# A change to a kernel

A Trainium2 kernel in raw Bass. Each change is traced through the code before it is run; then its result is given, and at the end why.

## The kernel

This version passes the check below. Parts that the changes do not touch are left out, as marked.

~~~python
from contextlib import ExitStack
import numpy as np
import concourse.bass as bass
from concourse import mybir
P = 128
ALU = mybir.AluOpType
ACT = mybir.ActivationFunctionType
F32 = mybir.dt.float32
I32 = mybir.dt.int32
BF16 = mybir.dt.bfloat16
X = mybir.AxisListType.X
DIM = 128
H, DH = 16, 64
PAIRS = H // 2
INNER = H * DH
WIN = 32
KEYS = 2 * WIN
SEQ = 512
NU = SEQ // P
NW = P // WIN
QK_SCALE = 8.0
MAX_LOG_SCALE = float(np.log(1.0 / 0.01))
NORM_FLOOR = 1e-24
EPS = 1e-5
FH = int(DIM * 4 * 2 / 3)
CH = [P, P, FH - 2 * P]
NC = len(CH)
ONES_ROW = 96
NEG = -1e30
RS = 11
RS_POOL = 12
TILES = H * NU
def build(nc, x_in, consts, a_logit, a_bout, a_wqk, a_wv, a_wo, l_wqk, l_wv, l_wo, l_scale, l_w1, l_w2, l_small, out):
    NB = x_in.shape[0]
    L = l_w1.shape[0]
    NBLK = NB * NU
    x_dram = x_in.rearrange("b (k p) d -> p (b k) d", p=P)
    out_dram = out.rearrange("b (k p) d -> b p k d", p=P)
    with ExitStack() as ctx:
        def sb(name, shape, dt=F32):
            return ctx.enter_context(nc.sbuf_tensor(name, shape, dt))
        credits = {}
        def sem(name, credit=0):
            s = ctx.enter_context(nc.semaphore(name))
            credits[name] = (s, credit)
            return s
        def at(name, n):
            return n + credits[name][1]
        x = sb("x", [P, NBLK * DIM])
        acc = sb("acc", [P, NBLK * DIM])
        xin = sb("xin", [P, 2, DIM])
        xsT = sb("xsT", [P, WIN + SEQ + 1])
        xdup = sb("xdup", [P, NW, 2, KEYS])
        xw = sb("xw", [P, NU, NW, DIM])
        qk = sb("qk", [P, 2 * INNER])
        sq = sb("sq", [P, 2 * INNER])
        t12 = sb("t12", [P, 4 * INNER])
        qn = sb("qn", [P, 2 * INNER])
        qT = sb("qT", [P, PAIRS, P])
        kpad = sb("kpad", [P, H, WIN + SEQ])
        es = sb("es", [P, INNER])
        pn = sb("pn", [P, INNER])
        pT = sb("pT", [P, PAIRS, P])
        y = sb("y", [P, H, P])
        wqk = sb("wqk", [P, 2 * INNER])
        wv = sb("wv", [P, PAIRS, DIM])
        wo = sb("wo", [P, PAIRS, DIM])
        mh = sb("mh", [P, H, DIM])
        cst = sb("cst", [P, P + 2 * KEYS])
        tab = sb("tab", [P, 2, NU, 2, DH])
        tabl = sb("tabl", [P, 2, NU, 2, DH])
        qks = sb("qks", [P, 2, DH])
        mask = sb("mask", [P, 2, H // 2, KEYS], BF16)
        identb = sb("identb", [P, P], BF16)
        onesd = sb("onesd", [P, P])
        ss = sb("ss", [P, 2 * H])
        c15 = sb("c15", [P, 2 * H])
        rn = sb("rn", [P, 2 * H])
        rt = sb("rt", [P, 2 * H])
        mx = sb("mx", [P, H])
        den = sb("den", [P, H])
        rden = sb("rden", [P, H])
        sc = sb("sc", [P, H])
        boutb = sb("boutb", [P, DIM])
        st = sb("st", [P, NU, 6])
        agg = sb("agg", [P, NU, 2])
        mv = sb("mv", [P, NBLK, 2])
        av = sb("av", [P, NBLK])
        rstd = sb("rstd", [P, NBLK])
        artmp = sb("artmp", [P, NBLK])
        ass = sb("ass", [P, 2, 2 * H])
        arn = sb("arn", [P, 2, 2 * H])
        art = sb("art", [P, 2, 2 * H])
        amx = sb("amx", [P, 4])
        anm = sb("anm", [P, 4])
        aden = sb("aden", [P, 4])
        ardn = sb("ardn", [P, 4])
        w1 = sb("w1", [P, 2 * FH])
        w1s = sb("w1s", [P, 2 * FH])
        w2 = sb("w2", [P, NC, DIM])
        sm = sb("sm", [P, 2 + 2 * NC])
        b1s = sb("b1s", [P, 2 * NC])
        fh = sb("fh", [P, NC, SEQ])
        ident = cst[:, 0:P]
        t1 = t12[:, 0:2 * INNER]
        t2 = t12[:, 2 * INNER:4 * INNER]
        kflat = kpad[:].rearrange("p h c -> p (h c)")
        qTA = kflat[:, 0:PAIRS * SEQ].rearrange("p (h c) -> p h c", h=PAIRS)
        kTA = kflat[:, PAIRS * SEQ:2 * PAIRS * SEQ].rearrange("p (h c) -> p h c", h=PAIRS)
        pTA = t12[:].rearrange("p (s k q) -> p s k q", s=2, k=NU)
        eA = es[:].rearrange("p (s k) -> p s k", s=2)
        yA = y[:].rearrange("p h c -> p (h c)")
        xnb = pn[:, 0:SEQ]
        qkA, sqA = (qk[:], t1), (sq[:], t2)
        qnA = (qn[:], xw[:].rearrange("p u w d -> p (u w d)"))
        xnT = xsT[:, WIN:WIN + SEQ]
        fin = qk[:, 0:SEQ]
        fT = qk[:, SEQ:2 * SEQ]
        fdg = qk[:, 2 * SEQ:3 * SEQ]
        fd = sq[:, 0:SEQ]
        fsq = sq[:, SEQ:2 * SEQ]
        fxn = sq[:, 2 * SEQ:3 * SEQ]
        fg = t12[:, 0:2 * SEQ].rearrange("p (s c) -> p s c", s=2)
        ps = ctx.enter_context(nc.psum_tensor("ps", [P, 8 * 512], F32))
        def bank(n, w=1):
            return ps[:, 512 * n:512 * (n + w)]
        pool0, pool1, pool2, pool3 = bank(0, 2), bank(2, 2), bank(4, 2), bank(6, 2)
        ps_out, ps_x = bank(6), bank(7)
        sbank = (0, 1, 7)
        s_ld = sem("s_ld")
# ... lines 131 to 134 left out
        s_mask = sem("s_mask")
        s_row = sem("s_row")
        s_zero = sem("s_zero")
        s_sc = sem("s_sc")
# ... lines 139 to 200 left out
        l_den = sem("l_den")
        l_rd = sem("l_rd")
        l_p = sem("l_p", 1)
        l_pt = sem("l_pt", 1)
        l_pT = sem("l_pT")
        l_y0 = sem("l_y0")
        l_y1 = sem("l_y1")
        l_y0sb = sem("l_y0sb", 1)
        l_y1sb = sem("l_y1sb", 3)
        l_o = sem("l_o", 1)
        l_x = sem("l_x", 1)
        f_w = sem("f_w")
        f_b = sem("f_b")
        f_bs = sem("f_bs")
        f_in = sem("f_in")
        f_xt = sem("f_xt", 1)
        f_T = sem("f_T")
        f_mu = sem("f_mu")
        f_d = sem("f_d")
        f_sq = sem("f_sq")
        f_var = sem("f_var")
        f_dg = sem("f_dg")
        f_bc = sem("f_bc")
        f_xn = sem("f_xn", 1)
        f_u = sem("f_u", 1)
        f_g = sem("f_g")
        f_h = sem("f_h", 2)
        f_o = sem("f_o", 1)
        f_x = sem("f_x", 1)
        s_fin = sem("s_fin")
        s_out = sem("s_out")
        def keys(odd, u):
            rows = slice(odd * DH, (odd + 1) * DH)
            return (kpad[rows].rearrange("p (a s) c -> p a s c", s=2)[:, :, odd, WIN + u * P:WIN + (u + 1) * P],
                    pool1[rows].rearrange("p (h c) -> p h c", h=PAIRS))
        def layer_blocks(eng, l, turn):
            g0 = l * NBLK
            for c in (-3, -2, -1):
                turn(g0, 0, c, False)
            if NB > 1:
                with eng.Fori(0, NB - 1) as b:
                    for c in range(NU):
                        turn(g0 + b * NU, b * NU, c, False)
            for c in range(NU):
                turn(g0 + (NB - 1) * NU, (NB - 1) * NU, c, True)
        def stages(c, last):
            return [c + k >= 0 and (not last or c + k < NU) for k in range(4)]
        def slot(h):
            return h % 2 * PAIRS + h // 2
        def heads(ap, n):
            return ap.rearrange("p (h d) -> p h d", h=n)
        def newton(pool, done, count, root, half, tmp):
            for step in range(RS_POOL):
                to, a, b, op = ((tmp, root, root, ALU.mult), (tmp, tmp, half, ALU.mult),
                                (tmp, c15[:], tmp, ALU.subtract), (root, root, tmp, ALU.mult))[step % 4]
                if step:
                    pool.wait_ge(done, count * RS_POOL + step)
                nc.gpsimd.tensor_tensor(to, a, b, op).then_inc(done, 1)
        def rsqrt(src, dst, tmp, calls, pre, const):
            steps = [0]
            def link(ins):
                steps[0] += 1
                ins.then_inc(s_rs, 1)
                if steps[0] < RS:
                    nc.vector.wait_ge(s_rs, calls * RS + steps[0])
# ... lines 266 to 274 left out
        def _(sp):
# ... lines 276 to 282 left out
            for b in range(NB):
                sp.dma_start(acc[:, b * SEQ:(b + 1) * SEQ].rearrange("p (k d) -> p k d", k=NU),
                             x_dram[:, b * NU:(b + 1) * NU, :]).then_inc(s_ld, 16)
            def attention_weights(wqk_dram, wv_dram, wo_dram):
                sp.dma_start(wqk[:], wqk_dram).then_inc(s_wa, 16)
                sp.dma_start(wv[:].rearrange("p h d -> p (h d)"), wv_dram).then_inc(s_wa, 16)
                sp.dma_start(wo[:].rearrange("p h d -> p (h d)"), wo_dram).then_inc(s_wa, 16)
            def layer_row(ap, l):
                return ap[bass.ds(l, 1)].rearrange("a p n -> (a p) n")
            def layer_attention_weights(l):
                attention_weights(layer_row(l_wqk, l), layer_row(l_wv, l), layer_row(l_wo, l))
            def ffn_weights(l):
                sp.dma_start(w1[:], layer_row(l_w1, l)).then_inc(s_wf, 16)
                sp.dma_start(w2[:].rearrange("p c d -> p (c d)"), layer_row(l_w2, l)).then_inc(s_wf, 16)
                sp.dma_start(sm[:], layer_row(l_small, l)).then_inc(s_wf, 16)
                sp.dma_start(qks[:].rearrange("p a d -> p (a d)"),
                             l_scale[bass.ds(l, 1)].rearrange("a n -> (a n)").partition_broadcast(P)).then_inc(s_wqs, 16)
# ... lines 300 to 304 left out
            if L > 1:
                with sp.Fori(1, L) as l:
                    sp.wait_ge(l_pk, l * NBLK)
                    layer_attention_weights(l)
                    sp.wait_ge(f_x, at("f_x", l * NB))
                    ffn_weights(l)
            with sp.Fori(0, NB) as b:
                sp.wait_ge(s_fin, b + 1)
                sp.dma_start(out_dram[bass.ds(b, 1)].rearrange("b p k d -> p (b k) d"),
                             x[:, bass.ds(b * SEQ, SEQ)].rearrange("p (k d) -> p k d", k=NU)).then_inc(s_out, 16)
            sp.wait_ge(s_out, 16 * NB)
        @block.gpsimd
        def _(pool):
            nc.gpsimd.memset(onesd[:], 1.0 / DIM).then_inc(s_avg, 1)
            nc.gpsimd.memset(c15[:], 1.5).then_inc(s_avg, 1)
            pool.wait_ge(s_avg, 2)
            with pool.Fori(0, NB) as b:
                pool.wait_ge(a_xn, b + 1)
                nc.gpsimd.tensor_copy(x[:, bass.ds(b * SEQ, SEQ)], xnb).then_inc(a_xcp, 1)
                for u in range(NU):
                    g = b * NU + u
# ... lines 326 to 329 left out
            nc.gpsimd.memset(kpad[:], 0.0).then_inc(s_zero, 1)
            def turn(g, lb, c, last):
                has = stages(c, last)
                if has[2]:
                    n = c + 2
# ... lines 335 to 351 left out
        def _(act):
# ... lines 353 to 360 left out
            with act.Fori(0, NB) as b:
# ... lines 362 to 379 left out
                for n in range(TILES + 2 * NU):
# ... lines 381 to 387 left out
                    if 1 <= n <= TILES:
# ... lines 389 to 393 left out
                        act.activation(pTA[:, h % 2, :, qb * P:(qb + 1) * P],
                                       bank(2 + m % 2).rearrange("p (k q) -> p k q", k=NU), ACT.Copy).then_inc(a_ptsb, 1)
                    if n >= 2 * NU and n % NU == 0:
                        h = n // NU - 2
                        act.wait_ge(a_y, b * H + (h + 1))
                        act.activation(yA[:, (h % 2) * SEQ:(h % 2 + 1) * SEQ], bank(4 + h % 2), ACT.Copy).then_inc(a_ysb, 1)
            def windows(u):
                a = xsT[:, u * P:u * P + KEYS]
                return bass.AP(a.tensor, a.offset, [list(a.ap[0]), [WIN, NW], [1, KEYS]])
            def copy_y(count, odd, done_y, copied, src):
                act.wait_ge(done_y, count)
                act.activation(y[:].rearrange("p (a s) (w q) -> p s w a q", s=2, w=NW)[:, odd],
                               src.rearrange("p (w a q) -> p w a q", w=NW, a=PAIRS), ACT.Copy).then_inc(copied, 1)
            def turn(g, lb, c, last):
                has = stages(c, last)
                if has[3]:
                    n = c + 3
                    act.wait_ge(l_xt, at("l_xt", g + (n - 1)))
                    act.activation(xin[:, n % 2], x[:, bass.ds((lb + n) * DIM, DIM)], ACT.Copy).then_inc(l_xin, 1)
                if has[2]:
                    n = c + 2
# ... lines 415 to 450 left out
                if has[3]:
                    n = c + 3
                    u = n % NU
                    act.wait_ge(l_xt, at("l_xt", g + (n + 1)))
                    act.activation(xsT[0:DH, WIN + u * P:WIN + (u + 1) * P], ps_x[0:DH, 0:P], ACT.Copy)
                    act.activation(xsT[DH:P, WIN + 1 + u * P:WIN + 1 + (u + 1) * P], ps_x[DH:P, 0:P],
                                   ACT.Copy).then_inc(l_xsT, 1)
                    act.wait_ge(l_xsT, g + (n + 1))
# ... lines 459 to 467 left out
            def ffn_in(n, b):
                act.wait_ge(f_xt, at("f_xt", n))
                act.activation(fin, x[:, bass.ds(b * SEQ, SEQ)], ACT.Copy).then_inc(f_in, 1)
            def ffn_copy(n):
                act.wait_ge(f_xt, at("f_xt", n + 1))
                act.activation(fT[0:DH, :], bank(0)[0:DH, :], ACT.Copy)
                act.activation(fT[DH:P, 1:SEQ], bank(0)[DH:P, 0:SEQ - 1], ACT.Copy).then_inc(f_T, 1)
            def ffn_square(n):
                act.wait_ge(f_d, n + 1)
                act.activation(fsq, fd, ACT.Square).then_inc(f_sq, 1)
            def ffn_gelu(n, c):
                act.wait_ge(f_u, at("f_u", n * NC + (c + 1)))
                act.wait_ge(f_h, at("f_h", n * NC + (c - 1)))
                act.activation(fg[0:CH[c], c % 2], bank((5, 7, 5)[c])[0:CH[c], :], ACT.Gelu,
                               bias=b1s[0:CH[c], NC + c:NC + c + 1]).then_inc(f_g, 1)
            act.wait_ge(s_zero, 2)
            act.wait_ge(a_xcp, at("a_xcp", NB))
            with act.Fori(0, L) as l:
                act.wait_ge(f_x, at("f_x", l * NB))
                layer_blocks(act, l, turn)
                act.wait_ge(l_x, at("l_x", (l + 1) * NBLK))
                ffn_in(l * NB, 0)
                act.wait_ge(f_xt, at("f_xt", l * NB + 1))
                act.activation(fT[DH:P, 0:1], xsT[DH:P, 0:1], ACT.Copy)
                ffn_copy(l * NB)
                ffn_in(l * NB + 1, 1)
                ffn_square(l * NB)
                ffn_copy(l * NB + 1)
                ffn_in(l * NB + 2, 2)
                act.wait_ge(f_bs, l + 1)
                def ffn_turn(n, b, ahead):
                    ffn_gelu(n, 0)
                    if ahead >= 1:
                        ffn_square(n + 1)
                    ffn_gelu(n, 1)
                    ffn_gelu(n, 2)
                    if ahead >= 2:
                        ffn_copy(n + 2)
                    if ahead >= 3:
                        ffn_in(n + 3, b + 3)
                with act.Fori(0, NB - 3) as b:
                    ffn_turn(l * NB + b, b, 3)
                for ahead in (2, 1, 0):
                    ffn_turn(l * NB + (NB - 1 - ahead), NB - 1 - ahead, ahead)
        @block.vector
        def _(dve):
            def fold(n):
                dve.wait_ge(s_m, n + 1)
                nc.vector.tensor_copy(mh[:].rearrange("p h d -> p (h d)"), bank(2, 4)).then_inc(s_msb, 1)
            dve.wait_ge(s_ld, 16 * (4 + NB))
            nc.vector.tensor_scalar(sc[:], sc[:], MAX_LOG_SCALE, None, ALU.min).then_inc(s_sc, 1)
            nc.vector.memset(fh[DH:P, NC - 1], 0.0).then_inc(s_row, 1)
            dve.wait_ge(s_row, 1)
            nc.vector.memset(fh[ONES_ROW:ONES_ROW + 1, NC - 1], 1.0).then_inc(s_row, 1)
            fold(0)
            dve.wait_ge(s_sc, 2)
            with dve.Fori(0, NB) as b:
                for u in range(NU):
                    if u == 0:
                        dve.wait_ge(a_mvc, at("a_mvc", b))
                    stat = nc.vector.bn_stats(st[:, u], acc[:, bass.ds(b * SEQ + u * P, P)])
                stat.then_inc(a_st, 1)
                dve.wait_ge(a_st, b + 1)
                nc.vector.memset(rt[:, 0:NU], 0.0)
                for u in range(NU):
                    stat = nc.vector.bn_aggr(agg[:, u], st[:, u])
                stat.then_inc(a_mv, 1)
                dve.wait_ge(a_mv, at("a_mv", b + 1))
                nc.vector.tensor_copy(mv[:, bass.ds(b * NU, NU)], agg[:]).then_inc(a_mvc, 1)
            dve.wait_ge(a_mvc, at("a_mvc", NB))
            rsqrt((mv[:, :, 1], av[:]), rstd[:], artmp[:], 0, ALU.add, EPS)
            dve.wait_ge(s_rs, RS)
            with dve.Fori(0, NB) as b:
                tokens = acc[:, bass.ds(b * SEQ, SEQ)]
                dve.wait_ge(a_xcp, at("a_xcp", b))
                nc.vector.tensor_tensor(heads(xnb, NU), heads(tokens, NU),
                                        mv[:, bass.ds(b * NU, NU), 0:1].to_broadcast([P, NU, DIM]), ALU.subtract).then_inc(a_dev, 1)
                dve.wait_ge(a_dev, b + 1)
                nc.vector.tensor_tensor(heads(xnb, NU), heads(xnb, NU),
                                        rstd[:, bass.ds(b * NU, NU)].unsqueeze(2).to_broadcast([P, NU, DIM]),
                                        ALU.mult).then_inc(a_xn, 1)
                def norms(u):
                    g = b * NU + u
                    half = ass[:, u % 2]
                    dve.wait_ge(a_sq, g + 1)
                    nc.vector.tensor_reduce(half, heads(sqA[u % 2], 2 * H), X, ALU.add).then_inc(a_ss, 1)
                    dve.wait_ge(a_ss, g + 1)
                    nc.vector.tensor_scalar(half, half, NORM_FLOOR, 0.5, ALU.max, ALU.mult).then_inc(a_fl, 1)
                    dve.wait_ge(a_fl, g + 1)
                    nc.vector.tensor_scalar(arn[:, u % 2].bitcast(I32), half.bitcast(I32), -0.5,
                                            float(0x5F3759DF - (1 << 22)), ALU.mult, ALU.add).then_inc(a_gs, 1)
                def normalize(u):
                    g, v = b * NU + u, u % 2
                    dve.wait_ge(a_rs, (g + 1) * RS_POOL)
                    dve.wait_ge(a_t, at("a_t", (g - 1) * 2))
                    nc.vector.tensor_tensor(heads(qnA[v], 2 * H), heads(qkA[v], 2 * H),
                                            arn[:, v].unsqueeze(2).to_broadcast([P, 2 * H, DH]), ALU.mult).then_inc(a_qn, 1)
                for u in range(0, NU, 2):
                    norms(u)
# ... lines 567 to 571 left out
                for n in range(TILES + 1):
                    if n < TILES:
                        h, i = n // NU, n % 4
                        dve.wait_ge(a_s, b * TILES + (n + 1))
                        nc.vector.tensor_reduce(amx[:, i:i + 1], bank(sbank[n % 3]), X, ALU.max).then_inc(a_mx, 1)
                        dve.wait_ge(a_mx, b * TILES + (n + 1))
                        nc.vector.tensor_scalar(anm[:, i:i + 1], amx[:, i:i + 1], sc[:, h:h + 1], -1.0,
# ... lines 579 to 585 left out
                tokens_b = tokens.rearrange("p (k d) -> p k d", k=NU)
                nc.vector.tensor_tensor(tokens_b, tokens_b, boutb[:].unsqueeze(1).to_broadcast([P, NU, DIM]),
                                        ALU.add).then_inc(a_b, 1)
                dve.wait_ge(a_b, b + 1)
                dve.wait_ge(a_o, b + 1)
                nc.vector.tensor_tensor(tokens, tokens, ps_out, ALU.add).then_inc(a_acc, 1)
            FIRST = 1
            def scale_tables(l):
                dve.wait_ge(s_wqs, (l + 1) * 16)
                nc.vector.tensor_tensor(tabl[:, 0].rearrange("p b c d -> p b (c d)"), tab[:, 0].rearrange("p b c d -> p b (c d)"),
                                        qks[:].rearrange("p c d -> p (c d)").unsqueeze(1).to_broadcast([P, NU, 2 * DH]),
                                        ALU.mult)
                for lo, hi in ((0, DH // 2), (DH // 2, 0)):
                    t = nc.vector.tensor_tensor(tabl[:, 1, :, :, lo:lo + DH // 2], tab[:, 1, :, :, lo:lo + DH // 2],
                                                qks[:, :, hi:hi + DH // 2].unsqueeze(1).to_broadcast([P, NU, 2, DH // 2]),
                                                ALU.mult)
                t.then_inc(s_tab, 1)
                dve.wait_ge(s_tab, l + 1)
            def turn(g, lb, c, last):
                has = stages(c, last)
                def odd_keys(n):
                    dve.wait_ge(l_tk, at("l_tk", g + (n + 1)))
                    nc.vector.tensor_copy(*keys(1, n % NU)).then_inc(l_kT2, 1)
                if has[1] and not has[2]:
                    odd_keys(c + 1)
                if has[2]:
                    n = c + 2
                    u = n % NU
                    for i, copied in enumerate((l_q, l_k)):
# ... lines 615 to 619 left out
                        if i == 0:
                            dve.wait_ge(l_qn, at("l_qn", g + n))
                        nc.vector.tensor_tensor(t13, q3, tabl[:, 0, u, i].unsqueeze(1).to_broadcast([P, H, DH]), ALU.mult)
                        for lo, hi in ((0, DH // 2), (DH // 2, 0)):
                            sine = nc.vector.tensor_tensor(
                                t23[:, :, lo:lo + DH // 2], q3[:, :, hi:hi + DH // 2],
                                tabl[:, 1, u, i, lo:lo + DH // 2].unsqueeze(1).to_broadcast([P, H, DH // 2]), ALU.mult)
                        sine.then_inc(l_rp, 1)
                    dve.wait_ge(l_sq, at("l_sq", g + (n + 1)))
# ... lines 629 to 648 left out
                if has[0]:
                    n = c
                    dve.wait_ge(l_o, at("l_o", g + (n + 1)))
                    xb = x[:, bass.ds((lb + n) * DIM, DIM)]
                    nc.vector.tensor_tensor(xb, xb, ps_out[:, 0:DIM], ALU.add).then_inc(l_x, 1)
                if has[2]:
                    n = c + 2
                    dve.wait_ge(l_rs, (g + (n + 1)) * RS_POOL)
                    dve.wait_ge(l_tk, at("l_tk", g + n))
                    nc.vector.tensor_tensor(heads(qn[:], 2 * H), heads(t1, 2 * H),
                                            rn[:].unsqueeze(2).to_broadcast([P, 2 * H, DH]), ALU.mult).then_inc(l_qn, 1)
            def ffn_bias(l):
                dve.wait_ge(s_wf, (l + 1) * 48)
                nc.vector.tensor_scalar(w1s[:], w1[:], sm[:, 0:1], None, ALU.mult).then_inc(f_w, 1)
                dve.wait_ge(f_b, l + 1)
                for half in range(2):
                    c0 = half * NC
                    nc.vector.tensor_tensor(b1s[:, c0:c0 + NC - 1], sm[:, 2 + c0:1 + c0 + NC], bank(1)[:, c0:c0 + NC - 1], ALU.add)
                    last = nc.vector.tensor_tensor(b1s[0:CH[-1], c0 + NC - 1:c0 + NC], sm[0:CH[-1], 1 + c0 + NC:2 + c0 + NC],
                                                   bank(1)[0:CH[-1], c0 + NC - 1:c0 + NC], ALU.add)
                last.then_inc(f_bs, 1)
                dve.wait_ge(f_bs, l + 1)
            def ffn_deviation(n):
                dve.wait_ge(f_mu, n + 1)
                dve.wait_ge(f_xn, at("f_xn", n))
                nc.vector.tensor_tensor(fd, fT, bank(1), ALU.subtract).then_inc(f_d, 1)
            def ffn_rstd(n):
                dve.wait_ge(f_var, n + 1)
                rsqrt((bank(2)[:, 0:NU], ss[:, 0:NU]), rn[:, 0:NU], rt[:, 0:NU], n + FIRST, ALU.add, EPS)
                dve.wait_ge(s_rs, (n + (FIRST + 1)) * RS)
                for k in range(NU):
                    dg = nc.vector.tensor_scalar(fdg[:, k * P:(k + 1) * P], ident, rn[:, k:k + 1], float(DIM),
                                                 ALU.mult, ALU.mult)
                dg.then_inc(f_dg, 1)
            def ffn_norm(n):
                dve.wait_ge(f_bc, n + 1)
                dve.wait_ge(f_u, at("f_u", n * NC))
                nc.vector.tensor_tensor(fxn, fd, bank(3), ALU.mult).then_inc(f_xn, 1)
            def ffn_gate(n, c):
                dve.wait_ge(f_g, n * NC + (c + 1))
                if c == 0:
                    dve.wait_ge(f_o, at("f_o", n))
                nc.vector.scalar_tensor_tensor(out=fh[0:CH[c], c], in0=bank((4, 6, 4)[c])[0:CH[c], :],
                                               scalar=b1s[0:CH[c], c:c + 1], in1=fg[0:CH[c], c % 2],
                                               op0=ALU.add, op1=ALU.mult).then_inc(f_h, 1)
            def ffn_add(n, b):
                dve.wait_ge(f_o, at("f_o", n + 1))
                xb = x[:, bass.ds(b * SEQ, SEQ)]
                nc.vector.tensor_tensor(xb, xb, bank(6), ALU.add).then_inc(f_x, 1)
            with dve.Fori(0, L) as l:
                fold(l + 1)
                scale_tables(l)
                layer_blocks(dve, l, turn)
                n0 = l * NB
                ffn_bias(l)
                ffn_deviation(n0)
                ffn_rstd(n0)
                ffn_norm(n0)
                if NB > 1:
                    with dve.Fori(0, NB - 1) as b:
                        n = l * NB + b
                        ffn_deviation(n + 1)
                        ffn_gate(n, 0)
                        ffn_gate(n, 1)
                        ffn_rstd(n + 1)
                        ffn_gate(n, 2)
                        ffn_norm(n + 1)
                        ffn_add(n, b)
                for c in range(NC):
                    ffn_gate(l * NB + (NB - 1), c)
                ffn_add(l * NB + (NB - 1), NB - 1)
            dve.wait_ge(f_x, at("f_x", L * NB))
            with dve.Fori(0, NB) as b:
                xb = x[:, bass.ds(b * SEQ, SEQ)]
                nc.vector.tensor_tensor(xb, xb, acc[:, bass.ds(b * SEQ, SEQ)], ALU.add).then_inc(s_fin, 1)
        @block.tensor
        def _(pe):
            def fold(n):
                pe.wait_ge(s_wa, (n + 1) * 48)
                for h in range(H):
                    rows = slice(h % 2 * DH, (h % 2 + 1) * DH)
                    to = slot(h)
                    m = nc.tensor.matmul(bank(2 + to // 4)[:, to % 4 * DIM:(to % 4 + 1) * DIM], wv[rows, h // 2], wo[rows, h // 2],
                                         start=True, stop=True)
                m.then_inc(s_m, 1)
            def project(src, i, pool):
                for s in range(2):
                    m = nc.tensor.matmul(pool[:, s * 512:(s + 1) * 512], src,
                                         wqk[:, i * INNER + s * 512:i * INNER + (s + 1) * 512], start=True, stop=True)
                return m
            def transposes(i, pool, src):
                for a in range(PAIRS):
                    t = nc.tensor.transpose(pool[:, a * P:(a + 1) * P], src[:, i * INNER + a * P:i * INNER + (a + 1) * P], ident)
                return t
            pe.wait_ge(s_ld, 16 * (4 + NB))
            pe.wait_ge(s_avg, 1)
            pe.wait_ge(s_mask, 3)
            pe.wait_ge(s_row, 2)
            fold(0)
            pe.wait_ge(s_msb, 1)
            with pe.Fori(0, NB) as b:
                pe.wait_ge(a_xn, b + 1)
                for u in range(NU):
                    t = nc.tensor.transpose(ps_x[:, u * P:(u + 1) * P], xnb[:, u * P:(u + 1) * P], ident)
                t.then_inc(a_xt, 1)
                pe.wait_ge(a_xtsb, b + 1)
# ... lines 755 to 767 left out
                def scores(n):
                    h, qb = n // NU, n % NU
                    rows = slice(h % 2 * DH, (h % 2 + 1) * DH)
                    if n >= 3:
                        pe.wait_ge(a_e, b * TILES + (n - 2))
                    nc.tensor.matmul(bank(sbank[n % 3]), qTA[rows, h // 2, qb * P:(qb + 1) * P], kTA[rows, h // 2, :],
                                     start=True, stop=True).then_inc(a_s, 1)
                scores(0)
                scores(1)
                for n in range(TILES + 2 * NU + 1):
                    if n + 2 < TILES:
                        scores(n + 2)
                    if n < TILES:
# ... lines 781 to 783 left out
                        for k in range(NU):
                            t = nc.tensor.transpose(bank(2 + n % 2)[:, k * P:(k + 1) * P], eA[:, n % 2, k * P:(k + 1) * P], ident)
                        t.then_inc(a_pt, 1)
                    h, k = n // NU - 1, n % NU
                    if 0 <= h < H:
                        if k == 0:
                            pe.wait_ge(a_ptsb, b * TILES + n)
                        m = nc.tensor.matmul(bank(4 + h % 2), xnb[:, k * P:(k + 1) * P], pTA[:, h % 2, k, :],
                                             start=(k == 0), stop=(k == NU - 1))
                        if k == NU - 1:
                            m.then_inc(a_y, 1)
                    h, k = (n - 1) // NU - 2, (n - 1) % NU
                    if 0 <= h < H:
                        if k == 0:
                            pe.wait_ge(a_ysb, b * H + (h + 1))
                        m = nc.tensor.matmul(ps_out[:, k * DIM:(k + 1) * DIM], yA[:, h % 2 * SEQ + k * P:h % 2 * SEQ + (k + 1) * P],
                                             mh[:, slot(h)], start=(h == 0 and k == 0), stop=(h == H - 1), skip_group_check=True)
                        if h == H - 1 and k == NU - 1:
                            m.then_inc(a_o, 1)
            def turn(g, lb, c, last):
                has = stages(c, last)
                if has[2]:
                    n = c + 2
# ... lines 807 to 828 left out
                if has[0]:
# ... lines 830 to 832 left out
                    for a in range(PAIRS):
                        t = nc.tensor.transpose(pool2[:, a * P:(a + 1) * P], pn[:, a * P:(a + 1) * P], ident)
                    t.then_inc(l_pt, 1)
                if has[2]:
                    n = c + 2
                    pe.wait_ge(l_xdup, g + (n + 1))
                    for w in range(NW):
                        t = nc.tensor.transpose(ps_x[:, w * DIM:(w + 1) * DIM], xdup[:, w].rearrange("p a k -> p (a k)"), ident)
                    t.then_inc(l_xw, 1)
                if has[1]:
# ... lines 843 to 847 left out
                    for s in range(2):
                        nc.tensor.matmul(pool0[:, s * 512:(s + 1) * 512], identb[:],
                                         mask[:, 0 if u == 0 else 1].rearrange("p h k -> p (h k)"), start=True, stop=False,
                                         skip_group_check=True)
                    for a in range(PAIRS):
                        for w in range(NW):
                            key0 = u * P + w * WIN
                            m = nc.tensor.matmul(pool0[w * WIN:(w + 1) * WIN, a * 2 * KEYS:(a + 1) * 2 * KEYS],
                                                 qT[:, a, w * WIN:(w + 1) * WIN], kpad[:, 2 * a:2 * a + 2, key0:key0 + KEYS],
                                                 start=False, stop=True, skip_group_check=True)
                    m.then_inc(l_s, 1)
                if has[0]:
# ... lines 860 to 863 left out
                if has[3]:
                    n = c + 3
                    pe.wait_ge(l_xin, g + (n + 1))
                    pe.wait_ge(l_xwsb, at("l_xwsb", g + n))
                    nc.tensor.transpose(ps_x[:, 0:P], xin[:, n % 2], ident).then_inc(l_xt, 1)
                if has[0]:
                    n = c
# ... lines 871 to 876 left out
                if has[0]:
# ... lines 878 to 880 left out
                    for odd in range(2):
                        if odd:
                            pe.wait_ge(l_y1sb, at("l_y1sb", g + (n + 1)))
                        for h in range(odd, H, 2):
                            m = nc.tensor.matmul(ps_out[:, 0:DIM], y[:, h], mh[:, slot(h)], start=(h == 0), stop=(h == H - 1))
                    m.then_inc(l_o, 1)
            def windows_times(odd, n, pool):
                rows = slice(odd * KEYS, (odd + 1) * KEYS)
                for w in range(NW):
                    m = nc.tensor.matmul(pool[:, w * PAIRS * WIN:(w + 1) * PAIRS * WIN], xw[rows, n % NU, w],
                                         pT[rows, :, w * WIN:(w + 1) * WIN], start=True, stop=True)
                return m
            def ffn_transpose(n):
                pe.wait_ge(f_in, n + 1)
                for k in range(NU):
                    t = nc.tensor.transpose(bank(0)[:, k * P:(k + 1) * P], fin[:, k * P:(k + 1) * P], ident)
                t.then_inc(f_xt, 1)
            def ffn_mean(n):
                pe.wait_ge(f_T, n + 1)
                nc.tensor.matmul(bank(1), onesd[:], fT, start=True, stop=True).then_inc(f_mu, 1)
            def ffn_variance(n):
                pe.wait_ge(f_sq, n + 1)
                for k in range(NU):
                    m = nc.tensor.matmul(bank(2)[:, k:k + 1], fsq[:, k * P:(k + 1) * P], onesd[:, 0:1], start=True, stop=True)
                m.then_inc(f_var, 1)
            def ffn_spread(n):
                pe.wait_ge(f_dg, n + 1)
                nc.tensor.matmul(bank(3), onesd[:], fdg, start=True, stop=True).then_inc(f_bc, 1)
            def ffn_up(n, c):
                if c == 0:
                    pe.wait_ge(f_xn, at("f_xn", n + 1))
                elif c == 1:
                    pe.wait_ge(f_x, at("f_x", n))
                else:
                    pe.wait_ge(f_h, at("f_h", n * NC + 1))
                for half in range(2):
                    m = nc.tensor.matmul(bank((4, 6, 4)[c] + half)[0:CH[c], :],
                                         w1s[:, half * FH + c * P:half * FH + c * P + CH[c]], fxn, start=True, stop=True)
                m.then_inc(f_u, 1)
            def ffn_down(n):
                pe.wait_ge(f_h, at("f_h", n * NC + NC))
                for k in range(NU):
                    for c in range(NC):
                        rows = P if c < NC - 1 else ONES_ROW + 1
                        m = nc.tensor.matmul(bank(6)[:, k * DIM:(k + 1) * DIM], fh[0:rows, c, k * P:(k + 1) * P],
                                             w2[0:rows, c], start=(c == 0), stop=(c == NC - 1))
                m.then_inc(f_o, 1)
            with pe.Fori(0, L) as l:
                fold(l + 1)
                pe.wait_ge(s_msb, l + 2)
                layer_blocks(pe, l, turn)
                pe.wait_ge(l_x, at("l_x", (l + 1) * NBLK))
                pe.wait_ge(s_wf, (l + 1) * 48)
                pe.wait_ge(f_w, l + 1)
                for half in range(2):
                    for c in range(NC):
                        col = half * NC + c
                        m = nc.tensor.matmul(bank(1)[0:CH[c], col:col + 1],
                                             w1[:, half * FH + c * P:half * FH + c * P + CH[c]], sm[:, 1:2], start=True, stop=True)
                m.then_inc(f_b, 1)
                pe.wait_ge(f_bs, l + 1)
                ffn_transpose(l * NB)
                ffn_mean(l * NB)
                ffn_transpose(l * NB + 1)
                ffn_variance(l * NB)
                ffn_spread(l * NB)
                def ffn_turn(n, ahead):
                    ffn_up(n, 0)
                    if ahead >= 1:
                        ffn_mean(n + 1)
                    ffn_up(n, 1)
                    if ahead >= 1:
                        ffn_variance(n + 1)
                    ffn_up(n, 2)
                    if ahead >= 2:
                        ffn_transpose(n + 2)
                    if ahead >= 1:
                        ffn_spread(n + 1)
                    ffn_down(n)
                with pe.Fori(0, NB - 2) as b:
                    ffn_turn(l * NB + b, 2)
                for ahead in (1, 0):
                    ffn_turn(l * NB + (NB - 1 - ahead), ahead)
def constants():
    q = np.arange(P)[:, None]
    key = np.arange(KEYS)[None, :]
    inside = (q % WIN <= key) & (key <= q % WIN + WIN)
    first = inside & ((q >= WIN) | (key >= WIN))
    masks = [np.where(m, 0.0, NEG) for m in (first, inside)]
    half = np.arange(0, DH, 2, dtype=np.float32)
    inv_freq = (np.float32(1.0) / np.float32(10000.0) ** (half / np.float32(DH))).astype(np.float32)
    t = np.arange(SEQ, dtype=np.float32)
    freqs = t[:, None] * inv_freq[None, :]
    freqs = np.concatenate([freqs, freqs], -1)
    base = (half + np.float32(0.4 * DH)) / np.float32(1.4 * DH)
    scale = base[None, :] ** ((t - SEQ // 2) / np.float32(WIN // 2))[:, None]
    scale = np.concatenate([scale, scale], -1)
    sign = np.where(np.arange(DH) < DH // 2, -1.0, 1.0)
    cos, sin = np.cos(freqs), np.sin(freqs) * sign
    tables = np.stack([np.stack([cos * scale, cos / scale], 1), np.stack([sin * scale, sin / scale], 1)])
    tables = tables.reshape(2, NU, P, 2, DH).transpose(2, 0, 1, 3, 4).reshape(P, -1)
    return np.ascontiguousarray(np.concatenate([np.eye(P)] + masks + [tables], 1).astype(np.float32))
def pairs_of_heads(w):
    lead = w.shape[:-2]
    n = w.shape[-1]
    w = w.reshape(*lead, PAIRS, P, n)
    return np.ascontiguousarray(np.moveaxis(w, -3, -2)).reshape(*lead, P, PAIRS * n)
def kernel(**inputs):
    import concourse.bacc as bacc
    from concourse.bass_utils import run_bass_kernel_spmd
    get = {k: np.asarray(v) for k, v in inputs.items()}
    x_in = get["L0_attn_x"]
    wqkv_a, wqkv = get["L0_attn_w_qkv"], get["L0_ffn_Wqkv"]
    L = wqkv.shape[0]
    w2 = get["L0_ffn_W2"]
    w2p = np.zeros((L, NC * P, DIM), np.float32)
    w2p[:, 0:FH] = w2
    w2p[:, (NC - 1) * P + ONES_ROW] = get["L0_ffn_b2"]
    small = np.zeros((L, P, 2 + 2 * NC), np.float32)
    small[:, :, 0] = get["L0_ffn_ln_g"]
    small[:, :, 1] = get["L0_ffn_ln_b"]
    for half in range(2):
        for c in range(NC):
            lo = half * FH + c * P
            small[:, 0:CH[c], 2 + half * NC + c] = get["L0_ffn_b1"][:, lo:lo + CH[c]]
    arrays = {
        "x_in": x_in,
# ... lines 1008 to 1017 left out
        "l_w1": get["L0_ffn_W1"],
        "l_w2": w2p.reshape(L, NC, P, DIM).transpose(0, 2, 1, 3).reshape(L, P, NC * DIM),
        "l_small": small,
    }
    arrays = {k: np.ascontiguousarray(v) for k, v in arrays.items()}
    nc = bacc.Bacc("TRN2", target_bir_lowering=False, num_devices=1)
    aps = {k: nc.dram_tensor(f"in_{k}", v.shape, F32, kind="ExternalInput").ap() for k, v in arrays.items()}
    out = nc.dram_tensor("out_0_dram", x_in.shape, F32, kind="ExternalOutput").ap()
# ... lines 1026 to 1029 left out
~~~

## The check

Each version is built for the chip and then run in the instruction-level simulator with its race detector on. The run must end, and the outputs must be finite and agree with the reference within bounds. A version can fail by a data race, a semaphore race, a deadlock, NaN or inf, wrong values, a read of memory that it has not written, or a refusal by the build. The simulator fills memory that was never written with NaN and refuses most reads of bytes that still belong to an earlier tile. The race detector takes semaphore waits and drains, with what follows from them, as order. Queue order serves between TensorE's matmuls and transposes, except in the row-tile case below; on another engine it does not order a compute instruction's write after an earlier compute instruction's read, whatever the distance. It also counts as data races, when nothing orders them, two engines on one PSUM bank and 32-partition quadrant, reads included; two matmuls from different row tiles of one tiling mode into one bank and quadrant; and two Pool instructions in which different Q7 cores both read or both write the same 16 partitions, the cores being counted from each operand's start partition. A wait on an engine's compute instruction covers its earlier compute instructions. Most reads of SBUF or PSUM bytes last written under another tensor's name are refused, padding included.

## Change 1, to the kernel above

~~~diff
--- before.py
+++ after.py
@@ -100,7 +100,7 @@
         w2 = sb("w2", [P, NC, DIM])
         sm = sb("sm", [P, 2 + 2 * NC])
         b1s = sb("b1s", [P, 2 * NC])
-        fh = sb("fh", [P, NC, SEQ])
+        fh = sb("fh", [P, 2, NC, SEQ])
         ident = cst[:, 0:P]
         t1 = t12[:, 0:2 * INNER]
         t2 = t12[:, 2 * INNER:4 * INNER]
@@ -225,8 +225,8 @@
         f_u = sem("f_u", 1)
         f_g = sem("f_g")
         f_h = sem("f_h", 2)
-        f_o = sem("f_o", 1)
-        f_x = sem("f_x", 1)
+        f_o = sem("f_o", 2)
+        f_x = sem("f_x", 2)
         s_fin = sem("s_fin")
         s_out = sem("s_out")
         def keys(odd, u):
@@ -516,9 +516,9 @@
                 nc.vector.tensor_copy(mh[:].rearrange("p h d -> p (h d)"), bank(2, 4)).then_inc(s_msb, 1)
             dve.wait_ge(s_ld, 16 * (4 + NB))
             nc.vector.tensor_scalar(sc[:], sc[:], MAX_LOG_SCALE, None, ALU.min).then_inc(s_sc, 1)
-            nc.vector.memset(fh[DH:P, NC - 1], 0.0).then_inc(s_row, 1)
+            nc.vector.memset(fh[DH:P, :, NC - 1], 0.0).then_inc(s_row, 1)
             dve.wait_ge(s_row, 1)
-            nc.vector.memset(fh[ONES_ROW:ONES_ROW + 1, NC - 1], 1.0).then_inc(s_row, 1)
+            nc.vector.memset(fh[ONES_ROW:ONES_ROW + 1, :, NC - 1], 1.0).then_inc(s_row, 1)
             fold(0)
             dve.wait_ge(s_sc, 2)
             with dve.Fori(0, NB) as b:
@@ -684,11 +684,11 @@
                 dve.wait_ge(f_bc, n + 1)
                 dve.wait_ge(f_u, at("f_u", n * NC))
                 nc.vector.tensor_tensor(fxn, fd, bank(3), ALU.mult).then_inc(f_xn, 1)
-            def ffn_gate(n, c):
+            def ffn_gate(n, parity, c):
                 dve.wait_ge(f_g, n * NC + (c + 1))
                 if c == 0:
-                    dve.wait_ge(f_o, at("f_o", n))
-                nc.vector.scalar_tensor_tensor(out=fh[0:CH[c], c], in0=bank((4, 6, 4)[c])[0:CH[c], :],
+                    dve.wait_ge(f_o, at("f_o", n - 1))
+                nc.vector.scalar_tensor_tensor(out=fh[0:CH[c], parity, c], in0=bank((4, 6, 4)[c])[0:CH[c], :],
                                                scalar=b1s[0:CH[c], c:c + 1], in1=fg[0:CH[c], c % 2],
                                                op0=ALU.add, op1=ALU.mult).then_inc(f_h, 1)
             def ffn_add(n, b):
@@ -704,18 +704,24 @@
                 ffn_deviation(n0)
                 ffn_rstd(n0)
                 ffn_norm(n0)
-                if NB > 1:
-                    with dve.Fori(0, NB - 1) as b:
-                        n = l * NB + b
+                def ffn_turn(b, parity, first=False, last=False):
+                    n = l * NB + b
+                    if not last:
                         ffn_deviation(n + 1)
-                        ffn_gate(n, 0)
-                        ffn_gate(n, 1)
+                    ffn_gate(n, parity, 0)
+                    ffn_gate(n, parity, 1)
+                    if not last:
                         ffn_rstd(n + 1)
-                        ffn_gate(n, 2)
+                    ffn_gate(n, parity, 2)
+                    if not last:
                         ffn_norm(n + 1)
-                        ffn_add(n, b)
-                for c in range(NC):
-                    ffn_gate(l * NB + (NB - 1), c)
+                    if not first:
+                        ffn_add(n - 1, b - 1)
+                ffn_turn(0, 0, first=True)
+                with dve.Fori(0, NB // 2 - 1) as pair:
+                    ffn_turn(pair * 2 + 1, 1)
+                    ffn_turn(pair * 2 + 2, 0)
+                ffn_turn(NB - 1, 1, last=True)
                 ffn_add(l * NB + (NB - 1), NB - 1)
             dve.wait_ge(f_x, at("f_x", L * NB))
             with dve.Fori(0, NB) as b:
@@ -910,19 +916,19 @@
                 if c == 0:
                     pe.wait_ge(f_xn, at("f_xn", n + 1))
                 elif c == 1:
-                    pe.wait_ge(f_x, at("f_x", n))
+                    pe.wait_ge(f_x, at("f_x", n - 1))
                 else:
                     pe.wait_ge(f_h, at("f_h", n * NC + 1))
                 for half in range(2):
                     m = nc.tensor.matmul(bank((4, 6, 4)[c] + half)[0:CH[c], :],
                                          w1s[:, half * FH + c * P:half * FH + c * P + CH[c]], fxn, start=True, stop=True)
                 m.then_inc(f_u, 1)
-            def ffn_down(n):
-                pe.wait_ge(f_h, at("f_h", n * NC + NC))
+            def ffn_down(n, parity, done):
+                pe.wait_ge(f_h, at("f_h", done))
                 for k in range(NU):
                     for c in range(NC):
                         rows = P if c < NC - 1 else ONES_ROW + 1
-                        m = nc.tensor.matmul(bank(6)[:, k * DIM:(k + 1) * DIM], fh[0:rows, c, k * P:(k + 1) * P],
+                        m = nc.tensor.matmul(bank(6)[:, k * DIM:(k + 1) * DIM], fh[0:rows, parity, c, k * P:(k + 1) * P],
                                              w2[0:rows, c], start=(c == 0), stop=(c == NC - 1))
                 m.then_inc(f_o, 1)
             with pe.Fori(0, L) as l:
@@ -944,7 +950,8 @@
                 ffn_transpose(l * NB + 1)
                 ffn_variance(l * NB)
                 ffn_spread(l * NB)
-                def ffn_turn(n, ahead):
+                def ffn_turn(b, parity, ahead, first=False):
+                    n = l * NB + b
                     ffn_up(n, 0)
                     if ahead >= 1:
                         ffn_mean(n + 1)
@@ -954,13 +961,19 @@
                     ffn_up(n, 2)
                     if ahead >= 2:
                         ffn_transpose(n + 2)
+                    if not first:
+                        ffn_down(n - 1, 1 - parity, n * NC + 2)
                     if ahead >= 1:
                         ffn_spread(n + 1)
-                    ffn_down(n)
-                with pe.Fori(0, NB - 2) as b:
-                    ffn_turn(l * NB + b, 2)
-                for ahead in (1, 0):
-                    ffn_turn(l * NB + (NB - 1 - ahead), ahead)
+                ffn_turn(0, 0, 2, first=True)
+                with pe.Fori(0, NB // 2 - 2) as pair:
+                    ffn_turn(pair * 2 + 1, 1, 2)
+                    ffn_turn(pair * 2 + 2, 0, 2)
+                ffn_turn(NB - 3, 1, 2)
+                ffn_turn(NB - 2, 0, 1)
+                ffn_turn(NB - 1, 1, 0)
+                pe.wait_ge(f_x, at("f_x", l * NB + (NB - 1)))
+                ffn_down(l * NB + (NB - 1), 1, (l + 1) * NB * NC)
 def constants():
     q = np.arange(P)[:, None]
     key = np.arange(KEYS)[None, :]
~~~

### Trace

1. The diff, hunk by hunk.
- `fh` goes from [P, 3, 512] to [P, 2, 3, 512] fp32, 6144 to 12288 bytes.
- The credits of `f_o` and `f_x` go from 1 to 2.
- The two setup memsets cover both halves of `fh`.
- `ffn_gate` takes a parity and waits `f_o` at n-1.
- The DVE FFN loop is peeled and unrolled by two; `ffn_add(n - 1, b - 1)` runs a turn late.
- On PE, `ffn_up(n, 1)` waits `f_x` at n-1. `ffn_down` takes a parity and a count, moves after the next `ffn_up(·, 2)` and `ffn_transpose`, and touches bank 6.
- The PE loop is peeled and paired, with a tail wait on `f_x`.

2. Space. NB is not printed. In floats per partition, `xin` to `xw` make 3361. `qk` to `y` add 25088, giving 28449. `wqk` to `mh` give 34593, and `cst` to `identb` give 37601. The small ones to `ardn` give 38289. `w1` to `b1s` give 40051, and with `fh` the total is 43123 floats, or 172492 bytes. `x`, `acc` and the per-block statistics add NB * 4176. NB = 8 gives 205900 bytes against about 208 KiB, so about 7 KB is free. The old kernel fitted only for NB up to 11, and the new one fits up to 9. The pairing needs an even NB, so 8 is used below; the drawn value is unseen.

3. Trips at NB = 8. DVE does b = 0 (parity 0), then `Fori(0, 3)` gives (1,2), (3,4), (5,6) with parities 1, 0, then b = 7 parity 1. PE does b = 0, `Fori(0, 2)` gives 1..4, then 5 (1), 6 (0), 7 (1). Parity is b % 2 on both. `ffn_down(n - 1, 1 - parity, ...)` therefore reads the half that `ffn_gate(n - 1, ...)` wrote. The tail reads half 1 for b = 7, also right. Transposes are b+2 for b = 0..5, ending at 7, and ACT's unchanged loop supplies the same inputs.

4. Is `fh` overwritten under a reader? `ffn_gate(n, p, 0)` overwrites what down(n-2) read. It waits for n-1 downs, which are indices 0..n-2. At n = 0 the threshold is -1 + 2 = 1, met by the credit. At n = 1 it is 2, the credit alone, and half 1 has had no reader. At n = 2 it requires down(0). At n = 8 (layer 1) it requires down(6), the last reader of half 0; down(7) used half 1. Gates 1 and 2 follow that wait. The write after write on each half is ordered by the same chain.

5. Is every row initialised? The down reads 97 rows of c = 2, and the gate writes 0..84. `memset(fh[DH:P, :, NC - 1], 0.0)` gives 64..127 in both halves; after `s_row` 1, row 96 becomes 1.0 in both. PE waits `s_row` 2. Rows 85..95 are zero and finite in both halves. The start partitions are 64 and 96, and the counts 2 x 512 are a legal pattern in SBUF.

6. Bank 6, the riskiest place. It holds up(n,1), read by gate(n,1), then down(n-1), read by add(n-1), then up(n+1,1).
- down(n-1) waits `f_h` at n*3+2, meaning gates up to (n,1). That covers the reader of up(n,1) and all three gates of n-1. For n = 1 the count is 5: gates (0,0..2), (1,0), (1,1). Good.
- up(n+1,1) waits `f_x` at n, so adds 0..n-1 are done, including the reader of down(n-1).
- For n = 1, up(1,1) waits `f_x` at 0, met at once, since turn 0 has no add. Is gate(0,1) still reading bank 6, or `ffn_gelu(0, 1)` bank 7? PE's earlier up(1,0) waited `f_xn` for norm(1), issued by DVE after gate(0,2). A wait covers the earlier DVE instructions, and gate(0,1) had waited for its Gelu, so both reads are behind it.
- Tail: down(6) waits 23 gates, add(6) makes `f_x` 7, PE waits at 7, then down(7) waits all 24 gates. Then add(7).

7. Banks 4 and 5: up(n,2) waits gate(n,0), which followed Gelu(n,0) on bank 5. up(n+1,0) waits norm(n+1), which follows gate(n,2). The next layer's `fold` writes banks 2 to 5 after PE's tail wait for every gate; banks 2 and 3 had their last reads before norm(7), which up(7,0) awaited. Bank 6 in the next layer comes after `s_msb`, which DVE's `fold` signals behind add(7).

8. Can it stall? Take middle turn n = 3. PE up(3,0) needs norm(3), from DVE turn 2, which needs spread(3), issued in PE turn 2 after down(1). down(1) needs gates (2,0) and (2,1), which need down(0), already issued. PE up(3,1) needs add(1), at the end of DVE turn 2, which needs down(1), already issued. DVE then needs mean(4), issued after up(3,0), before its gates. down(2) needs gates (3,0), (3,1); these need only up(3,0), up(3,1), their Gelus and down(1). rstd(4) needs variance(4), issued before up(3,2). spread(4) follows down(2), norm(4) follows spread(4), add(2) follows down(2). Every dependence points backwards. The last turn has no norm and ends with add(6), which supplies the PE tail wait.

9. Does the delayed spread or add expose another buffer? `fT` is overwritten by `ffn_copy(n + 2)` after Gelu(n,2), which waits gate(n,0), behind deviation(n+1); turn 0 keeps this order. `fg[0]` is reused by Gelu(n+1,0) after up(n+1,0), hence after gate(n,2). `fxn` is rewritten by norm(n+1) after 3(n+1) ups. Bank 3 is rewritten by spread(n+1) after PE saw norm(n). The x block of add(n-1) was read by `ffn_in` long before, through the transpose chain. `w2` is reloaded after `f_x` at l*NB, which lies behind the last down. The final additions wait for all `f_x`.

10. Credits. `f_h` already has credit 2 and a first threshold of 1, and `l_y1sb` has 3. The lines that post credits are left out; printed `at` adds whatever credit is declared, and all users of `f_o` and `f_x` go through `at`. The smallest new thresholds are 1, none negative. Apart from the credit, each of these semaphores is still incremented by one engine in a row. DVE adds per layer: 0..6 in the turns plus 7, eight in all. PE downs: eight too. rstd calls: 1 + 7, so the `s_rs` counts hold.

11. Accumulation in bank 6: each k runs c = 0..2 with start and stop before the next start. A later start clears bits of finished groups only, and up(n,1) was one start matmul, already read.

12. Weighing: no fault was found. The riskiest access is down(n-1) writing bank 6 between up(n,1) and add(n-1). The lines `ffn_down(n - 1, 1 - parity, n * NC + 2)` and `pe.wait_ge(f_x, at("f_x", n - 1))`, with the tail wait, close it. What remains open is an odd or larger NB and the unseen credit code. The forecast is a pass.

Verdict before the run: it passes the check (chance of passing: 91 in 100).

### Result

The version passed the check.

## Why change 1 passed

A near version failed with a data race:

~~~text
PsumBankConflict: PSUM bank conflict (core 0): DVE READ(ps) and the earlier PE WRITE(ps) both use PSUM bank 6, partitions 0-31, and nothing orders them: the earlier instruction is PE instruction #7428 and engine DVE is only synchronized with PE instructions through #7418.
Prior Instruction I-5988 :  PE Matmult out=[dt.float32@ps_set+3456:[[4096, 128], [1, 128]]] in=[dt.float32@w2_set:[[384, 128], [1, 128]], dt.float32@fh_set+1920:[[3072, 128], [1, 128]]] start_tensor_calc=True stop_tensor_calc=False tile_size=(128, 128) tile_position=(0, 0) 
[cut]
~~~

From that version to this one:

~~~diff
--- before.py
+++ after.py
@@ -973,4 +973,5 @@
                 ffn_turn(NB - 2, 0, 1)
                 ffn_turn(NB - 1, 1, 0)
+                pe.wait_ge(f_x, at("f_x", l * NB + (NB - 1)))
                 ffn_down(l * NB + (NB - 1), 1, (l + 1) * NB * NC)
 def constants():
~~~

The version holds most narrowly at the layer tail, in PSUM bank 6. DVE's last turn ends with `ffn_add(n - 1, b - 1)`, which reads `bank(6)` holding the result of the down-projection of block NB - 2. The final `ffn_down` writes the same bank. Its own wait, `f_h` at `(l + 1) * NB * NC`, covers every gate, but the add is issued after the last gate, so that wait leaves the add unordered. `pe.wait_ge(f_x, at("f_x", l * NB + (NB - 1)))` makes PE wait for that add.

The near version lacks only this line, and its message shows the result: a DVE read and a PE write, both on bank 6. The printed write fits the final down. `ps_set+3456` is bank 6 (3072) plus 384, so k = 3. `fh_set+1920` is parity 1 (1536) plus 384, so c = 0. That is the tenth matmul of a twelve-matmul down, and #7428 lies ten after #7418. So #7418 is likely the last matmul of the preceding down, for which the add waited. The message does not name the DVE instruction; the add is the likely one.

The deciding rule, two engines on one bank and quadrant without order, comes from the check and the message, and the Trainium skill's PSUM page states the same hazard. Inside the loop, `pe.wait_ge(f_x, at("f_x", n - 1))` before `ffn_up(n, 1)` orders the earlier adds.

On a chip. No chip run of this version is shown, and a pass in the simulator leaves that open.

The trace in hindsight. The forecast was right. Step 6 decided it: it follows bank 6 through up, gate, down and add, and its tail count (23 gates, `f_x` 7, then 24 gates) recounts correctly at NB = 8.

Step 7 says banks 2 and 3 "had their last reads before norm(7)". For bank 3 that is false: `ffn_norm` itself reads `bank(3)`, so norm(7) is the last read. The closure stands, because `up(7,0)` waits for norm(7).

Steps 2 and 3 used NB = 8, a guess, and step 10 left the credit posting to unseen lines. The pass settles that the real NB and the raised credits work for these inputs. The sums in step 2 recount to 172492 and 205900 bytes.

To carry over. When an accumulate or add that reads a PSUM bank is moved one turn later, check the peeled tail as well as the loop. A wait on the last gate does not cover an add issued after it, so the next writer of that bank needs a wait that covers the add.
